# A change to a kernel

A Trainium2 kernel in Tile. Each change is traced through the code before it is run; then its result is given, and at the end why.

## The inputs

The reference program's inputs, by name, type and shape:

~~~text
x: float32 [2, 512, 256]
ctx_1024: float32 [2, 1024, 256]
mask_BxS2_if0: int32 [2, 1024]
g_xattn: float32 [4]
g_ffn: float32 [4]
L0_xattn_Wk: float32 [256, 256]
L0_xattn_bk: float32 [256]
L0_xattn_Wv: float32 [256, 256]
L0_xattn_bv: float32 [256]
L0_xattn_Wq: float32 [256, 256]
L0_xattn_bq: float32 [256]
L0_xattn_Woff: float32 [80, 256]
L0_xattn_boff: float32 [80]
L0_xattn_Wo: float32 [256, 256]
L0_xattn_bo: float32 [256]
L0_ffn_rhs: float32 [256, 256]
L1_xattn_Wq: float32 [16, 256, 8]
L1_xattn_Wk: float32 [16, 256, 8]
L1_xattn_Wv: float32 [16, 256, 8]
L1_xattn_Wo: float32 [128, 256]
L1_ffn_Wg: float32 [256, 8]
L1_ffn_bg: float32 [8]
L1_ffn_W1: float32 [8, 256, 1024]
L1_ffn_W2: float32 [8, 1024, 256]
L2_xattn_Wq: float32 [256, 256]
L2_xattn_bq: float32 [256]
L2_xattn_Wk: float32 [256, 256]
L2_xattn_bk: float32 [256]
L2_xattn_Wv: float32 [256, 256]
L2_xattn_bv: float32 [256]
L2_xattn_Wo: float32 [256, 256]
L2_xattn_bo: float32 [256]
L2_ffn_w1_w: float32 [1024, 256]
L2_ffn_w1_s: float32 [1024]
L2_ffn_w2_w: float32 [1024, 256]
L2_ffn_w2_s: float32 [1024]
L2_ffn_h1_w: float32 [1024, 1024]
L2_ffn_h1_s: float32 [1024]
L2_ffn_h2_w: float32 [1024, 1024]
L2_ffn_h2_s: float32 [1024]
L2_ffn_w3_w: float32 [256, 1024]
L2_ffn_w3_s: float32 [256]
L3_xattn_Wq: float32 [256, 32]
L3_xattn_bq: float32 [32]
L3_xattn_Wk: float32 [256, 32]
L3_xattn_bk: float32 [32]
L3_xattn_Wv: float32 [256, 32]
L3_xattn_bv: float32 [32]
L3_xattn_Wo: float32 [32, 256]
L3_xattn_bo: float32 [256]
L3_ffn_W_r: float32 [256, 256]
L3_ffn_W_k: float32 [256, 256]
L3_ffn_W_v: float32 [256, 256]
L3_ffn_mu_r: float32 [256]
L3_ffn_mu_k: float32 [256]
~~~

## The kernel

This version passes the check below. Parts that the changes do not touch are left out, as marked.

~~~python
from contextlib import ExitStack
import numpy as np
import concourse.bacc as bacc
import concourse.bass as bass
import concourse.tile as tile
from concourse import mybir
from concourse.bass import ts
from concourse.bass_utils import run_bass_kernel_spmd
from concourse.masks import make_identity
from concourse._compat import with_exitstack
# ... lines 11 to 16 stand in the diff
P = 128
B, S, D = 2, 512, 256
M = 1024
T = B * S
NB = T // P
BPB = S // P
DC = D // P
NH0, NK, HD0 = 16, 5, 16
NSMP = NH0 * NK
HID = 1024
HC = HID // P
NE = 8
CAP = 192
HCAP = CAP // 2
LN_EPS = 1e-5
MAGIC = 12582912.0
ROWS = {
    "g": 8, "boff": 80, "bq0": 256, "bo0": 256, "bg": 8,
    "bo2": 256, "w3s": 256, "bo3": 256,
}
COLS = {
    "bk0": 2, "bv0": 2, "bq0": 2, "heads": 64, "bq2": 4, "bk2": 2, "bv2": 2, "bv3": 1, "bk3": 1, "w1s": 8, "w2s": 8, "h1s": 8, "h2s": 8,
    "bq3": 2, "mur": 2, "muk": 2, "ends": 28,
}
def _offsets(sizes):
    at, out = 0, {}
    for name, n in sizes.items():
        out[name] = slice(at, at + n)
        at += n
    return out, at
ROW_AT, NROW = _offsets(ROWS)
COL_AT, NCOL = _offsets(COLS)
def ts_(i, n):
    return slice(i * n, (i + 1) * n)
def _bc(ap, shape):
    return ap.broadcast_to(shape)
class _Net:
    def __init__(self, ctx: ExitStack, tc: tile.TileContext, d, out):
# ... lines 55 to 60 left out
        self.sm = pool("sm", 3)
        self.pss = pool("pss", 2, space=bass.MemoryType.PSUM)
        self.ps1 = pool("ps1", 4, space=bass.MemoryType.PSUM)
        self.dram = pool("dram", 1, space=bass.MemoryType.DRAM)
        self.flip = 0
    def after_layer_0(self):
        self.big = self.ctx.enter_context(self.tc.tile_pool(name="big", bufs=1))
    def wide(self, name):
        return lambda shape: self.big.tile(shape, F32, tag="wide", name=name, bufs=4)
    def copy(self, out, in_):
        self.flip ^= 1
        if self.flip:
            self.nc.scalar.copy(out, in_)
        else:
            self.nc.vector.tensor_copy(out, in_)
    def row(self, name):
        return self.rows[:, ROW_AT[name]]
    def col(self, name):
        return self.cols[:, COL_AT[name]]
    def weight(self, name, k, n, pool, tag, **kw):
        w = pool.tile([P, k // P, n], F32, tag=tag, name=f"w_{name}", **kw)
        self.nc.sync.dma_start(w, self.d[name].rearrange("(c p) n -> p c n", p=P))
        return w
    def setup(self):
# ... lines 85 to 94 left out
        self.ones = self.const.tile([P, P], F32, name="ones")
        nc.vector.memset(self.ones, 1.0)
        self.tg = self.const.tile([P, 8], F32, name="tg")
    def load_context(self, half, b):
        for dc in range(DC):
            at = b * M + half * S
            self.nc.sync.dma_start(
                self.ctxT[:, dc, b, ts(half, S)], self.d["ctxT"][ts(dc, P), at : at + S]
# ... lines 103 to 106 left out
    def statistics(self, blocks=range(NB), in_order=False):
        nc = self.nc
        stay = self.tc.keep_in_program_order if in_order else lambda i: i
        st = self.sm.tile([P, NB, 6], F32, tag="st", name="st")
        mv = self.sm.tile([P, NB, 2], F32, tag="mv", name="mv")
# ... lines 112 to 114 left out
        rs = self.sm.tile([P, NB], F32, tag="rs", name="rs")
# ... lines 116 to 122 left out
        nb = self.sm.tile([P, NB], F32, tag="nb", name="nb")
        at = slice(blocks.start, blocks.stop)
        nc.vector.scalar_tensor_tensor(
            nb[:, at], mean[:, at], -1.0, rs[:, at], ALU.mult, ALU.mult
        )
        return mean, rs, nb
    def normalized(self, n, stats, h=None):
        if h is None:
            h = self.wk.tile([P, D], F32, tag="h", name="h", bufs=2)
        if len(stats) == 2:
            mean, rs = stats
            self.nc.vector.tensor_scalar(
                h, self.x[:, n, :], mean[:, n : n + 1], rs[:, n : n + 1], ALU.subtract, ALU.mult
            )
        else:
            _, rs, nb = stats
            self.nc.scalar.activation(
                h, self.x[:, n, :], AF.Identity, bias=nb[:, n : n + 1], scale=rs[:, n : n + 1]
            )
        return h
    def norm_transposed(self, blocks=range(NB), hT=None, in_order=False):
        stats = self.statistics(blocks, in_order)
        if hT is None:
            hT = self.hp.tile([P, DC, T], F32, tag="hT", name="hT")
        for n2 in range(blocks.start // 2, blocks.stop // 2):
            tp = self.ps1.tile([P, DC, 2, P], F32, tag="one", name="tp")
            for k in range(2):
                h = self.normalized(2 * n2 + k, stats)
                for dc in range(DC):
                    self.nc.tensor.transpose(tp[:, dc, k, :], h[:, ts(dc, P)], self.ident)
            self.copy(hT[:, :, ts(n2, 2 * P)], tp.rearrange("p c k t -> p c (k t)"))
        return hT
    def gated(self, bias, gate):
        t = self.wk.tile([P, D], F32, tag="bias", name="bias", bufs=1)
        self.nc.gpsimd.tensor_scalar(t, bias, self.tg[:, gate : gate + 1], None, ALU.mult)
# ... lines 158 to 161 left out
    def residual(self, n, ps, gate):
        nc = self.nc
        nc.vector.scalar_tensor_tensor(
            self.x[:, n, :], ps, self.tg[:, gate : gate + 1], self.x[:, n, :], ALU.mult, ALU.add
        )
    def project_out(self, n, o, width, w, gate, bank, copy):
# ... lines 168 to 174 left out
        copy(oT[:cp, :ncc, :], tp[:cp, :ncc, :])
        ps = bank(D)
# ... lines 177 to 180 left out
        self.residual(n, ps, gate)
    def sampled_attention(self):
        nc, tc = self.nc, self.tc
        with ExitStack() as ctx:
            lp = ctx.enter_context(tc.tile_pool(name="l0", bufs=1))
            self.ctx0 = lp.tile([P, DC, T], F32, name="ctx0")
            bad = lp.tile([P, 1], I32, name="bad")
            ln = lp.tile([P, 4, B], F32, name="ln")
            hT = self.hp.tile([P, DC, T], F32, tag="hT", name="hT")
            with tc.tile_pool(name="l0w", bufs=1) as wp:
                wq, wo = self.window_attention(lp, wp, hT, ln, bad)
            flag = nc.values_load(bad[0:1, 0:1], min_val=0, max_val=1)
            with tc.If(flag != 0):
                self.gathered_attention(hT, wq, ln)
            for n in range(NB):
                ps = self.ps1.tile([P, D], F32, tag="one", name="pso0")
# ... lines 197 to 202 left out
    def lengths(self, ln, mi):
        nc = self.nc
        mf = self.sm.tile([P, B, M // P], F32, tag="mf", name="mf")
        self.tc.keep_in_program_order(nc.vector.tensor_copy(mf, mi))
        ms = self.sm.tile([P, B], F32, tag="ms", name="ms")
        nc.vector.tensor_reduce(ms, mf, AX.X, ALU.add)
        pm = self.ps1.tile([P, B], F32, tag="one", name="pm")
        nc.tensor.matmul(pm, lhsT=self.ones, rhs=ms, start=True, stop=True)
# ... lines 211 to 216 left out
    def positions(self, lp):
        NS = NB * NSMP
        ii = lp.tile([P, NS], I32, tag="pr", bufs=6, name="ii")
# ... lines 220 to 226 left out
    def projected(self, w, c, b, src, tag="one"):
        ps = self.ps1.tile([P, S], F32, tag="one", name="pkv")
        for dc in range(DC):
            self.nc.tensor.matmul(
                ps, lhsT=w[:, dc, ts(c, P)], rhs=src[dc], start=(dc == 0), stop=(dc == DC - 1)
            )
        return ps
    def window_attention(self, op, lp, hT, ln, bad):
# ... lines 235 to 237 left out
        wq = self.weight("wqT0", D, D, op, "wq")
        wk = self.weight("wkT0", D, D, lp, "wk")
# ... lines 240 to 242 left out
        woff = self.weight("woffT0", D, NSMP, lp, "woff")
        first = ROW_AT["boff"].stop
        nc.sync.dma_start(self.rows[:, :first], self.d["rows"][:first].partition_broadcast(P))
        mask = self.sm.tile([P, B, M // P], I32, tag="mi", name="mi")
        nc.sync.dma_start(mask, self.d["mask"].rearrange("b (p c) -> p b c", p=P))
        warm = self.sm.tile([P, 1], F32, tag="ms", name="warm")
        tc.keep_in_program_order(nc.scalar.activation(warm, self.ones[:, :1], AF.Sqrt))
        self.load_context(0, 1)
        wv = self.weight("wvT0", D, D, lp, "wv")
# ... lines 252 to 256 left out
        ends = self.col("ends").rearrange("p (c b n) -> p c b n", c=DC, b=B)
        rT = self.weight("rhsT", D, D, lp, "rhsT")
        context = self.context_1(lp)
        next(context)
        wo = self.weight("woT0", D, D, op, "wo")
        heads = self.col("heads").rearrange("p (c h) -> p c h", c=DC)
        KW = lp.tile([P, DC, B, 520], F32, name="KW")
        VW = lp.tile([P, DC, B, 520], F32, name="VW")
        def inside(to, w, bias, b, c):
            ps = self.projected(w, c, b, [self.ctxT[:, dc, b, :S] for dc in range(DC)])
            nc.scalar.activation(
                to[:, c, b, 5 : 5 + S], ps, AF.Identity, bias=self.col(bias)[:, c : c + 1]
            )
        def edges(to, w, bias):
            ps = self.ps1.tile([P, DC, B, 7], F32, tag="one", name="edge")
            for c in range(DC):
# ... lines 273 to 277 left out
                for at, n in ((0, 5), (5, 2)):
                    nc.scalar.activation(
                        to[:, c, :, at + (at > 0) * S : at + (at > 0) * S + n],
                        ps[:, c, :, at : at + n], AF.Identity,
                        bias=self.col(bias)[:, c : c + 1],
                    )
        qT = lp.tile([P, DC, T], F32, name="qT0")
        def query(b, c):
            ps = self.projected(wq, c, b, [hT[:, dc, ts(b, S)] for dc in range(DC)])
            nc.scalar.activation(
                qT[:, c, ts(b, S)], ps, AF.Identity, bias=self.col("bq0")[:, c : c + 1]
            )
        self.norm_transposed(range(BPB), hT, in_order=True)
# ... lines 291 to 295 left out
        self.norm_transposed(range(BPB, NB), hT, in_order=True)
        edges(KW, wk, "bk0")
        shift = lp.tile([P, 5], F32, name="shift")
        for j, c in enumerate((2.0, 1.0, 0.0, -1.0, 0.5)):
# ... lines 300 to 311 left out
        A = lp.tile([P, NB, W, NH0], F32, name="A")
        nc.gpsimd.memset(A[:, :, NK:, :], 0.0)
        def between(n):
            for _ in range(n):
                next(context, None)
        def scores(b, sT):
            ps = [self.ps1.tile([P, S], F32, tag="one", name=f"ps0{w4}") for w4 in range(2)]
            for c in range(DC):
                q2 = _bc(qT[:, c, ts(b, S)].unsqueeze(1), [P, 2, S])
                for w4 in range(2):
                    for w2 in range(2):
                        w = 4 * w4 + 2 * w2
                        k = KW[:, c, b, w : w + S]
                        two = bass.AP(
# ... lines 326 to 328 left out
                        nc.vector.tensor_tensor(pr, q2, two, ALU.mult)
                        for i in range(2):
                            r = 32 * (2 * w2 + i)
# ... lines 332 to 336 left out
            for w4 in range(2):
                nc.scalar.copy(sT[:, w4, :], ps[w4])
            yield
        def by_token(sT):
            s = self.pss.tile([P, BPB, 2, 4, 32], F32, tag="sc", name="s0")
# ... lines 342 to 348 left out
            tp = self.ps1.tile([P, BPB, P], F32, tag="one", name="tpA")
# ... lines 350 to 354 left out
        def values(b, pool_adds):
            n = 1 if pool_adds else 2
            acc, due = [], []
            def sums():
                c, odd, pvs = due.pop()
                if odd == 0:
                    acc.append(self.ps1.tile([P, S], F32, tag="one", name="acc"))
# ... lines 362 to 372 left out
                    pw = [self.pss.tile([P, 2, S], F32, tag="sc", name="pw0") for _ in range(2)]
# ... lines 374 to 434 left out
        ps = self.ps1.tile([P, B], F32, tag="one", name="pcnt")
        nc.tensor.matmul(ps, lhsT=self.ones, rhs=fine[:, :B], start=True, stop=True)
# ... lines 437 to 453 left out
    def near_locations(self, lp, b, qT, woff, ln, pos, bp, below, shift, hat, fine):
        nc = self.nc
        N5 = BPB * NSMP
        ps = self.ps1.tile([P, BPB, NSMP], F32, tag="one", name="poff")
# ... lines 458 to 468 left out
        at = slice(b * N5, (b + 1) * N5)
        scale = lambda to, fr: nc.vector.tensor_scalar(
# ... lines 471 to 495 left out
    def window_weights(self, lp, b, s, hat, A):
# ... lines 497 to 501 left out
        sc, t = new("sc0", N5), new("sc1", N5)
        sw = s.rearrange("p n a w h -> p n (a w) h")
        for j in range(4):
            to = sc if j == 0 else t
# ... lines 506 to 512 left out
        flat = [P, N5 // NK, NK]
        nc.vector.tensor_reduce(mx, by_head(sc), AX.X, ALU.max)
        nc.vector.tensor_tensor(by_head(sc), by_head(sc), _bc(mx.unsqueeze(2), flat), ALU.subtract)
        nc.scalar.activation(sc, sc, AF.Exp, scale=0.5 * HD0**-0.5)
# ... lines 517 to 522 left out
        for j in range(4):
            at = A[:, b * BPB : (b + 1) * BPB, j : j + NK, :].rearrange("p n w h -> p n h w")
# ... lines 525 to 531 left out
    def gathered_attention(self, hT, wq, ln):
        nc, tc = self.nc, self.tc
        with ExitStack() as ctx:
# ... lines 535 to 540 left out
            for b in range(B):
                for j in range(M // P):
                    ps = self.pss.tile([P, 2, 512], F32, tag="sc", name="pkv")
# ... lines 544 to 552 left out
                    kv = lp.tile([P, NH0, 2, 32], F32, tag="kv", bufs=2, name="kv")
# ... lines 554 to 568 left out
                ps = self.ps1.tile([P, D], F32, tag="one", name="pq")
# ... lines 570 to 576 left out
            HB = NH0 // 2
            HS = HB * NK
# ... lines 579 to 596 left out
                tp = self.ps1.tile([P, DC, P], F32, tag="one", name="tpg")
# ... lines 598 to 614 left out
            ps = self.ps1.tile([P, NSMP], F32, tag="one", name="poff")
# ... lines 616 to 658 left out
        for w, at in ((wa, 0.0), (wb, -1.0)):
# ... lines 660 to 672 left out
    def sampled_block(self, l2, g, wa, wb, q, o, HB, HS):
        nc = self.nc
        kv = l2.tile([P, HS, 32], F32, tag="kvi", name="kvi")
# ... lines 676 to 687 left out
        sc = self.sm.tile([P, HB, NK], F32, tag="sc0", name="sc0")
# ... lines 689 to 692 left out
        nc.scalar.activation(sc, sc, AF.Exp, scale=HD0**-0.5)
# ... lines 694 to 722 left out
        tp = self.ps1.tile([P, DC, D], BF16, tag="one", name="tpr")
# ... lines 724 to 729 left out
        ps = self.ps1.tile([P, D], F32, tag="one", name="prs")
# ... lines 731 to 745 left out
        nc.vector.tensor_reduce(la, h4, AX.X, ALU.max, apply_absolute_value=True)
        nc.vector.tensor_scalar(la, la, 1e-12, 1.0 / 127.0, ALU.max, ALU.mult)
        nc.vector.reciprocal(lr, la)
        tp = self.pss.tile([P, BPB, DC, P], BF16, tag="sc", name="tpq")
# ... lines 750 to 757 left out
        ps = self.pss.tile([P, BPB, D], F32, tag="sc", name="pi8")
# ... lines 759 to 787 left out
    def keys(self, name, w, c, n, HD, bias, staged):
        nc = self.nc
        heads = slice(c * P // HD, c * P // HD + n // HD)
        for b in range(B):
            for t in range(M // 512):
                ps = self.ps1.tile([P, 512], F32, tag="one", name="pk")
# ... lines 794 to 806 left out
                at = b * M + t * 512
# ... lines 808 to 812 left out
                ps = self.ps1.tile([P, n], F32, tag="one", name="pv")
# ... lines 814 to 825 left out
    def context_1(self, lp):
# ... lines 827 to 830 left out
        v1 = [lp.tile([P, 512], F32, name=f"v1st{k}") for k in range(2)]
# ... lines 832 to 836 left out
        def to(b, j, ps):
# ... lines 838 to 842 left out
            at = ts(b * (M // P) + j, P)
# ... lines 844 to 847 left out
    def context_2(self):
# ... lines 849 to 852 left out
        V = [self.big.tile([P, M // P, 512], F32, tag=f"v{b}", name=f"V{b}") for b in range(B)]
        own = [self.own_columns(v.rearrange("p j c -> p (j c)"), 16) for v in V]
        def to(b, j, ps):
# ... lines 856 to 862 left out
    def loaded_keys(self, name, H, HD):
        nc = self.nc
        KT = []
        for g in range(H // 4):
            k = self.wide("KT")([P, B, M])
            nc.gpsimd.memset(k, 0.0)
            for h in range(4):
                nc.sync.dma_start(
                    k[32 * h : 32 * h + HD + 1].rearrange("r b m -> r (b m)"),
                    self.kd[name][4 * g + h],
                )
            KT.append(k)
        return KT
    def loaded_values(self, name, H):
        V = []
        for b in range(B):
            v = self.big.tile([P, M // P, H * 32], F32, tag=f"v{b}", name=f"V{b}")
            self.nc.sync.dma_start(
                v, self.vd[name][ts(b, M)].rearrange("(j p) c -> p j c", p=P)
            )
            V.append(v)
        return V
    def attention(
        self, name, KT, V, H, HD, scale, gate, before, bq=None, bv=None, bo=None, aside=None
    ):
# ... lines 888 to 897 left out
        banks = [self.ps1.tile([P, S], F32, tag="one", name=f"bank{k}") for k in range(4)]
# ... lines 899 to 901 left out
        hT = self.hp.tile([P, DC, T], F32, tag="hT", name="hT")
# ... lines 903 to 951 left out
        nms = [
            self.sm.tile([P, BPB, 4, 32], F32, tag=f"nms{k}", name=f"nms{k}", bufs=1)
# ... lines 954 to 958 left out
        N = len(groups)
# ... lines 960 to 962 left out
        part, augmented, later, out = {}, {}, [], {}
        def largest(u, ring=False):
# ... lines 965 to 967 left out
            if s == 0:
                part[n] = self.sm.tile([P, BPB, 2, 4], F32, tag="part", name="part", bufs=2)
            if ring:
                sc = [bank(512), bank(512)]
            else:
                both = self.pss.tile([P, 2, 512], F32, tag="sc", name="scores")
                sc = [both[:, 0, :], both[:, 1, :]]
# ... lines 975 to 980 left out
            to = part[n][:, k, half, 2 * pair : 2 * pair + 2]
# ... lines 982 to 1010 left out
        def values(n, j, e, at_end):
# ... lines 1012 to 1018 left out
            if j == 0:
                part["oT"] = self.big.tile([P, S], F32, tag="avT", name="avT", bufs=2)
# ... lines 1021 to 1024 left out
                t = self.big.tile([P, S], F32, tag="avj", name="avj", bufs=2)
                nc.scalar.copy(t, po)
                nc.gpsimd.tensor_tensor(part["oT"], part["oT"], t, ALU.add)
        def divided(n):
            b, g = groups[n]
            oT = part["oT"]
            if g == 0:
                out[b] = self.big.tile([P, BPB, HV], F32, tag="o4", name="o4", bufs=2)
# ... lines 1033 to 1037 left out
            rc = self.sm.tile([P, BPB, 4], F32, tag="rc", name="rc", bufs=2)
# ... lines 1039 to 1047 left out
        def finished(b, k):
            copy = self.copy if b else nc.vector.tensor_copy
            self.project_out(b * BPB + k, out[b][:, k, :], HV, wo, gate, bank, copy)
# ... lines 1051 to 1057 left out
        def up_to(u, lead=False):
            nonlocal ahead
            while ahead < min(u, N * NU):
                largest(ahead, lead and ahead // 2 % 2 == 1)
                ahead += 1
                if ahead % NU == 0:
                    later.append([2, augment, ahead // NU - 1])
                yield
        for k, _ in enumerate(up_to(LEAD, True)):
            run_later()
            if k % 2:
                next(second, None)
# ... lines 1070 to 1076 left out
        for n in range(N):
            b, g = groups[n]
            for j in range(NU // 2):
                at_end = ahead >= N * NU
                if at_end and not started:
                    started = True
                    for k in range(BPB):
                        later.append([2 + 3 * k, finished, 0, k])
                e = self.big.tile([P, 4, S], F32, tag="e", name="e", bufs=4)
                if at_end:
                    run_later()
                    sT = {h: bank(S) for h in range(2)}
                    both = self.pss.tile([P, 2, S], F32, tag="sc", name="sT")
# ... lines 1090 to 1097 left out
                later.append([LAG, values, n, j, e, at_end])
            later.append([LAG + 2, divided, n])
            if b and g == G - 1:
                warm = self.sm.tile([P, 1], F32, tag="ms", name="warm")
                self.tc.keep_in_program_order(
                    nc.scalar.activation(warm, self.ones[:, :1], AF.Sqrt)
                )
                for k in range(BPB):
                    later.append([LAG + 3, finished, b, k])
        while later:
            run_later()
    def moe_ffn(self, gate):
        nc, d = self.nc, self.d
        wg = self.weight("wg", D, NE, self.sm, "wg", bufs=1)
        def load(e):
            w1 = self.wide("w1e")([P, DC, HID])
            nc.sync.dma_start(w1, d["W1"][e].rearrange("(c p) n -> p c n", p=P))
            w2 = self.wide("w2e")([P, HC, D])
            nc.sync.dma_start(w2, d["W2"][e].rearrange("(c p) n -> p c n", p=P))
            return w1, w2
        ws = {e: load(e) for e in range(2)}
        V, values, keys = self.context_2()
        for _ in range(3):
            next(values)
        stats = self.statistics()
        rows = self.big.tile([P, NB, D], F32, tag="q", name="rows_h")
        hT = self.hp.tile([P, DC, T], F32, tag="hT", name="hT")
        for n2 in range(NB // 2):
            tp = self.ps1.tile([P, DC, 2, P], F32, tag="one", name="tp")
            for k in range(2):
                n = 2 * n2 + k
                nc.vector.tensor_scalar(
                    rows[:, n, :], self.x[:, n, :], stats[0][:, n : n + 1], stats[1][:, n : n + 1],
                    ALU.subtract, ALU.mult,
# ... lines 1132 to 1134 left out
            self.copy(hT[:, :, ts(n2, 2 * P)], tp.rearrange("p c k t -> p c (k t)"))
        p, dest, some, many = self.gates(gate, hT, wg, values)
        sent = []
        for n in range(NB):
            sent.append(
# ... lines 1140 to 1146 left out
            for other in sent[:-1]:
                self.tc.declare_no_dep(sent[-1].ins, other.ins, reason="rows to different places")
        xes = {}
        def fetch(e, eng):
            xes[e] = self.big.tile([HCAP, 2, D], F32, tag="avT", name="xe", bufs=2)
# ... lines 1152 to 1166 left out
        flag = nc.values_load(many[0:1, 0:1], min_val=0, max_val=1)
        with self.tc.If(flag != 0):
            self.all_experts(hT, p)
        def arrive(e):
            xe = xes[e]
            tp = self.ps1.tile([P, DC, 2, HCAP], F32, tag="one", name="tpx")
# ... lines 1173 to 1178 left out
            self.copy(xeT, tp.rearrange("p c t s -> p c (t s)"))
            return xeT
        def hidden(xeT, w1):
            h1 = self.big.tile([P, HC, CAP], F32, tag="e", name="h1", bufs=4)
            for fp in range(HC // 4):
                ps = self.pss.tile([P, 2, 2, 256], F32, tag="sc", name="ph1")
                for k in range(4):
                    for dc in range(DC):
                        nc.tensor.matmul(
                            ps[:, k // 2, k % 2, :CAP], lhsT=w1[:, dc, ts(4 * fp + k, P)],
                            rhs=xeT[:, dc, :], start=(dc == 0), stop=(dc == DC - 1),
                        )
                for k2 in range(2):
                    to, fr = h1[:, 4 * fp + 2 * k2 : 4 * fp + 2 * k2 + 2, :], ps[:, k2, :, :CAP]
                    if k2:
                        nc.vector.tensor_scalar(to, fr, 0.0, None, ALU.max)
                    else:
                        nc.scalar.activation(to, fr, AF.Relu)
            return h1
        def leave(e, h1, w2):
            for t in range(2):
                ps = self.ps1.tile([HCAP, D], F32, tag="one", name="py")
                for fc in range(HC):
                    nc.tensor.matmul(
                        ps, lhsT=h1[:, fc, ts(t, HCAP)], rhs=w2[:, fc, :],
                        start=(fc == 0), stop=(fc == HC - 1),
                    )
                y = self.big.tile([HCAP, D], F32, tag="avj", name="ye", bufs=2)
                self.copy(y, ps)
                nc.scalar.dma_start(self.yg[e * CAP + t * HCAP : e * CAP + (t + 1) * HCAP], y)
        before = None
        for e in range(NE):
# ... lines 1211 to 1213 left out
            h1 = hidden(xeT, ws[e][0])
            if before is not None:
                leave(*before)
            before = (e, h1, ws[e][1])
            if e + 1 < NE and e + 1 not in ws:
                ws[e + 1] = load(e + 1)
        leave(*before)
        KT = self.loaded_keys("l2", 16, 16)
        def rest(blocks, bank):
            y = self.big.tile([P, BPB, D], F32, tag="e", name="yn", bufs=4)
            for k, n in enumerate(blocks):
# ... lines 1225 to 1230 left out
            for k, n in enumerate(blocks):
# ... lines 1232 to 1236 left out
        return KT, V, rest
    def gates(self, gate, hT, wg, other):
        nc = self.nc
        ps = self.ps1.tile([P, NB, NE], F32, tag="one", name="plg")
        for n in range(NB):
            for dc in range(DC):
                nc.tensor.matmul(
                    ps[:, n, :], lhsT=hT[:, dc, ts(n, P)], rhs=wg[:, dc, :],
                    start=(dc == 0), stop=(dc == DC - 1),
                )
        for _ in range(6):
            next(other)
        sh = [P, NB, NE]
        new = lambda k, shape, dt=F32: self.sm.tile(shape, dt, tag=f"gt{k}", name=f"gt{k}", bufs=1)
        p, r, q = new(0, sh), new(1, [P, NB]), new(2, sh)
        nc.vector.tensor_tensor(p, ps, _bc(self.row("bg").unsqueeze(1), sh), ALU.add)
        nc.vector.tensor_reduce(r, p, AX.X, ALU.max)
        nc.vector.tensor_tensor(p, p, _bc(r.unsqueeze(2), sh), ALU.subtract)
        nc.scalar.activation(p, p, AF.Exp)
        nc.vector.tensor_reduce(r, p, AX.X, ALU.add)
# ... lines 1257 to 1259 left out
        nc.vector.tensor_reduce(r, p, AX.X, ALU.max)
        nc.vector.tensor_tensor(q, p, _bc(r.unsqueeze(2), sh), ALU.is_equal)
        nc.vector.tensor_tensor(q, q, _bc(rk.unsqueeze(1), sh), ALU.mult)
        nc.vector.tensor_reduce(r, q, AX.X, ALU.max)
# ... lines 1264 to 1269 left out
        flat = lambda t: t.rearrange("p n e -> p (n e)")
        pr = self.ps1.tile([P, NB, NE], F32, tag="one", name="prk")
        nc.tensor.matmul(flat(pr), lhsT=self.upper, rhs=flat(q), start=True, stop=False)
        nc.tensor.matmul(flat(pr), lhsT=self.ones, rhs=flat(qc[:, :NB, :]), start=False, stop=True)
        pd = self.ps1.tile([P, NB + 1, NE], F32, tag="one", name="pd")
        nc.tensor.matmul(flat(pd[:, :NB, :]), lhsT=self.ones, rhs=flat(p), start=True, stop=True)
        nc.tensor.matmul(pd[:, NB, :], lhsT=self.ones, rhs=qc[:, NB, :], start=True, stop=True)
        for _ in range(2):
            next(other)
        t, own, home = new(6, sh), new(7, [P, NB]), new(8, [P, NB])
        nc.vector.tensor_tensor(t, q, pr, ALU.mult)
        nc.vector.tensor_reduce(own, t, AX.X, ALU.add)
        nc.vector.tensor_tensor(t, q, _bc(self.first.unsqueeze(1), sh), ALU.mult)
        nc.vector.tensor_reduce(home, t, AX.X, ALU.add)
        nc.vector.tensor_tensor(home, home, own, ALU.add)
        nc.vector.tensor_scalar(own, own, float(CAP), None, ALU.is_ge)
        t2, dest = new(9, [P, NB]), new(10, [P, NB], I32)
        nc.vector.tensor_tensor(t2, self.behind, home, ALU.subtract)
        nc.vector.tensor_tensor(t2, t2, own, ALU.mult)
        nc.vector.tensor_tensor(dest, home, t2, ALU.add)
        dn, some, mx = new(4, [P, NE]), new(11, [P, NB]), new(12, [P, 1])
        few, many = new(13, [P, 1]), new(14, [P, 1], I32)
        nc.vector.tensor_reduce(mx, pd[:, NB, :], AX.X, ALU.max)
        nc.vector.tensor_scalar(few, mx, float(CAP), None, ALU.is_le)
        nc.vector.tensor_scalar(many, mx, float(CAP), None, ALU.is_gt)
        nc.vector.tensor_reduce(dn, pd[:, :NB, :].rearrange("p n e -> p e n"), AX.X, ALU.add)
# ... lines 1296 to 1298 left out
        nc.vector.tensor_scalar(p, p, float(T), self.tg[:, gate : gate + 1], ALU.mult, ALU.mult)
        nc.vector.tensor_reduce(some, p, AX.X, ALU.add)
        nc.vector.tensor_scalar(some, some, few, None, ALU.mult)
        return p, dest, some, many
    def prepare_routing(self):
# ... lines 1304 to 1308 left out
        for to, k in ((self.xg[: NE * CAP], NE * CAP // P), (self.yg[NE * CAP :], T // P)):
            nc.sync.dma_start(
                to.rearrange("(k p) f -> p k f", p=P), _bc(zero.unsqueeze(1), [P, k, D])
# ... lines 1312 to 1316 left out
        for to, n, step, base, by in (
            (self.rank, NE, -1, NE, 0), (self.first, NE, CAP, 0, 0), (self.behind, NB, P, NE * CAP, 1)
        ):
            i = self.sm.tile([P, 8], I32, tag="ri", name="ri", bufs=1)
            nc.gpsimd.iota(i, pattern=[[step, n]], base=base, channel_multiplier=by)
            nc.vector.tensor_copy(to, i)
        self.upper = self.const.tile([P, P], F32, name="upper")
        nc.gpsimd.memset(self.upper, 1.0)
        nc.gpsimd.affine_select(
            out=self.upper, in_=self.upper, pattern=[[1, P]], compare_op=ALU.is_gt, fill=0.0,
            base=0, channel_multiplier=-1,
        )
    def all_experts(self, hT, p):
        nc, d = self.nc, self.d
        for e in range(NE):
            w1 = self.big.tile([P, DC, HID], F32, tag="e", name="w1a", bufs=4)
            nc.sync.dma_start(w1, d["W1"][e].rearrange("(c p) n -> p c n", p=P))
            w2 = self.big.tile([P, HC, D], F32, tag="e", name="w2a", bufs=4)
            nc.sync.dma_start(w2, d["W2"][e].rearrange("(c p) n -> p c n", p=P))
            for t in range(2):
                h1 = [
                    self.big.tile([P, HC // 2, 512], F32, tag="e", name=f"h1{k}", bufs=4)
                    for k in range(2)
                ]
                for fc in range(HC):
                    ps = self.ps1.tile([P, 512], F32, tag="one", name="ph1")
                    for dc in range(DC):
                        nc.tensor.matmul(
                            ps, lhsT=w1[:, dc, ts(fc, P)], rhs=hT[:, dc, ts(t, 512)],
                            start=(dc == 0), stop=(dc == DC - 1),
                        )
                    nc.scalar.activation(h1[fc // 4][:, fc % 4, :], ps, AF.Relu)
                for n in range(t * BPB, (t + 1) * BPB):
                    ps = self.ps1.tile([P, D], F32, tag="one", name="py")
                    for fc in range(HC):
                        nc.tensor.matmul(
                            ps, lhsT=h1[fc // 4][:, fc % 4, ts(n % BPB, P)], rhs=w2[:, fc, :],
                            start=(fc == 0), stop=(fc == HC - 1),
                        )
                    nc.vector.scalar_tensor_tensor(
# ... lines 1357 to 1433 stand in the diff
        wr = self.weight("wrT", D, D, self.big, "wide", bufs=4)
        wkk = self.weight("wkT", D, D, self.big, "wide", bufs=4)
        wv = self.weight("wvT", D, D, self.big, "wide", bufs=4)
        om = self.sm.tile([P, 2 * DC], F32, tag="om", name="om", bufs=1)
        self.tc.keep_in_program_order(
            nc.vector.tensor_scalar(om[:, :DC], self.col("mur"), -1.0, 1.0, ALU.mult, ALU.add)
        )
        nc.vector.tensor_scalar(om[:, DC:], self.col("muk"), -1.0, 1.0, ALU.mult, ALU.add)
        hT = self.norm_transposed()
        mixed = []
        for i, (mu, tag) in enumerate((("mur", "v0"), ("muk", "v1"))):
            m = self.big.tile([P, DC, B, S], F32, tag=tag, name=f"mix_{mu}")
            for dc in range(DC):
                h = hT[:, dc, :].rearrange("p (b s) -> p b s", b=B)
                nc.vector.memset(m[:, dc, :, 0:1], 0.0)
                nc.vector.tensor_scalar(
                    m[:, dc, :, 1:], h[:, :, : S - 1], om[:, i * DC + dc : i * DC + dc + 1], None,
                    ALU.mult,
                )
                nc.vector.scalar_tensor_tensor(
                    m[:, dc], h, self.col(mu)[:, dc : dc + 1], m[:, dc], ALU.mult, ALU.add
                )
            mixed.append(m.rearrange("p c b s -> p c (b s)"))
        xr, xk = mixed
        kT = self.big.tile([P, DC, T], F32, tag="q", name="kact")
        for ec in range(DC):
            ps = self.pss.tile([P, T], F32, tag="sc", name="pkm")
# ... lines 1461 to 1466 left out
            rl = self.big.tile([P, T], F32, tag="o4", name="rl", bufs=2)
            nc.scalar.activation(rl, ps, AF.Relu)
            nc.vector.tensor_tensor(kT[:, ec, :], rl, rl, ALU.mult)
        for n in range(NB):
            pr = self.ps1.tile([P, D], F32, tag="one", name="pr3")
            pv = self.ps1.tile([P, D], F32, tag="one", name="pv3")
            for ps, a, w in ((pr, xr, wr), (pv, kT, wv)):
                for dc in range(DC):
                    nc.tensor.matmul(
                        ps, lhsT=a[:, dc, ts(n, P)], rhs=w[:, dc, :],
                        start=(dc == 0), stop=(dc == DC - 1),
                    )
            sg = self.wk.tile([P, D], F32, tag="res", name="sg")
            nc.scalar.activation(sg, pr, AF.Sigmoid)
            nc.vector.tensor_tensor(sg, sg, pv, ALU.mult)
            self.residual(n, sg, gate)
            done(n)
    def run(self):
        ov = self.out.rearrange("(n p) f -> p n f", p=P)
        self.setup()
        self.sampled_attention()
        self.after_layer_0()
        kv = self.loaded_keys("l1", 16, 8), self.loaded_values("l1", 16)
        self.attention(
            "l1", *kv, 16, 8, D**-0.5, 1, lambda blocks, bank: self.int8_ffn(4, blocks),
            aside=self.prepare_routing,
# ... lines 1493 to 1500 stand in the diff
            7, lambda n: self.nc.sync.dma_start(ov[:, n, :], self.x[:, n, :])
        )
@with_exitstack
def flamingo_kernel(ctx: ExitStack, tc: tile.TileContext, d, out):
    _Net(ctx, tc, d, out).run()
def _by_32(w, heads):
    hd = w.shape[-1] // heads
    out = np.zeros((*w.shape[:-1], heads, 32), w.dtype)
    out[..., :hd] = w.reshape(*w.shape[:-1], heads, hd)
    return out.reshape(*w.shape[:-1], heads * 32)
def _layout(i):
    i = {k: np.asarray(v) for k, v in i.items()}
    by_head = lambda w: w.transpose(1, 0, 2).reshape(D, -1)
    pair = lambda k, v: np.stack(
        [k.reshape(*k.shape[:-1], 16, 16), v.reshape(*v.shape[:-1], 16, 16)], axis=-2
    ).reshape(*k.shape[:-1], 512)
    d = {
        "x": i["x"].reshape(T, D),
        "ctxT": i["ctx_1024"].transpose(2, 0, 1).reshape(D, B * M),
        "mask": i["mask_BxS2_if0"],
        "wkvT0": pair(i["L0_xattn_Wk"].T, i["L0_xattn_Wv"].T),
        "wkT0": i["L0_xattn_Wk"].T,
        "wvT0": i["L0_xattn_Wv"].T,
# ... lines 1524 to 1537 left out
        "w1T": i["L2_ffn_w1_w"].T,
        "w2T": i["L2_ffn_w2_w"].T,
        "h1T": i["L2_ffn_h1_w"].T,
        "h2T": i["L2_ffn_h2_w"].T,
# ... lines 1542 to 1546 left out
    for name, heads in (("l2", 16), ("l3", 8)):
# ... lines 1548 to 1557 left out
    cols = {
# ... lines 1559 to 1561 left out
        "w1s": i["L2_ffn_w1_s"], "w2s": i["L2_ffn_w2_s"],
        "h1s": i["L2_ffn_h1_s"], "h2s": i["L2_ffn_h2_s"],
# ... lines 1564 to 1570 left out
    at = [*range(M - 5, M), S, S + 1]
    ends = d["ctxT"].reshape(DC, P, B, M)[..., at]
# ... lines 1573 to 1594 left out
~~~

## The check

Each version is built for the chip and then run in the instruction-level simulator with its race detector on. The run must end, and the outputs must be finite and agree with the reference within bounds. A version can fail by a data race, a semaphore race, a deadlock, NaN or inf, wrong values, a read of memory that it has not written, or a refusal by the build. The simulator fills memory that was never written with NaN and refuses most reads of bytes that still belong to an earlier tile. Tile gives a tile its slot at its first write; tiles of one tag take their slots in the order in which the code first writes them, while other ready work may be reordered; a deadlock over slots is found when the kernel is built.

## Change 1, to the kernel above

~~~diff
--- before.py
+++ after.py
@@ -11,6 +11,7 @@
 F32 = mybir.dt.float32
 I32 = mybir.dt.int32
 BF16 = mybir.dt.bfloat16
+U16 = mybir.dt.uint16
 AF = mybir.ActivationFunctionType
 ALU = mybir.AluOpType
 AX = mybir.AxisListType
@@ -1357,77 +1358,149 @@
                         self.x[:, n, :], ps, p[:, n, e : e + 1], self.x[:, n, :],
                         ALU.mult, ALU.add,
                     )
-    def ternary_ffn(self, gate):
-        nc = self.nc
-        w1 = self.weight("w1T", D, HID, self.big, "wide", bufs=4)
-        w2 = self.weight("w2T", D, HID, self.big, "wide", bufs=4)
+    def ternary_ffn(self, gate, loads):
+        nc, d = self.nc, self.d
+        w12 = self.big.tile([P, 2, DC, HID], F32, tag="v0", name="w12")
+        for k in range(2):
+            nc.sync.dma_start(w12[:, k], d[f"w{k + 1}T"].rearrange("(c p) n -> p c n", p=P))
+        NW = 2 + 2 * HC
+        low = self.sm.tile([P, NW], F32, tag="low", name="low", bufs=1)
+        seen = iter(range(NW))
+        def upper(w):
+            k = next(seen)
+            flat = w.rearrange("p c n -> p (c n)").bitcast(U16)
+            nc.vector.tensor_reduce(
+                low[:, k : k + 1], flat.rearrange("p (n two) -> p n two", two=2)[:, :, 0],
+                AX.X, ALU.max,
+            )
+            return w.bitcast(BF16).rearrange("p c (n two) -> p c n two", two=2)[:, :, :, 1]
+        def split(g, to, r):
+            hi, mid, lo = to
+            nc.scalar.copy(hi, g)
+            nc.vector.tensor_tensor(r, g, hi, ALU.subtract)
+            nc.scalar.copy(mid, r)
+            nc.vector.tensor_tensor(lo, r, mid, ALU.subtract)
         hT = self.norm_transposed()
-        def pairs(name):
-            t = [
-                self.big.tile([P, 2, T], F32, tag="e", name=f"{name}{k}", bufs=4)
-                for k in range(HC // 2)
-            ]
-            return lambda c, at: t[c // 2][:, c % 2, at]
-        def halves(name):
-            t = [self.big.tile([P, HC, 512], F32, tag=f"v{k}", name=f"{name}{k}") for k in range(2)]
-            return lambda c, at: t[at.start // 512][:, c, at.start % 512 : at.start % 512 + at.stop - at.start]
-        h1 = pairs("hid1")
+        parts = self.big.tile([P, 3, DC, T], BF16, tag="v1", name="hTs")
+        for n2 in range(NB // 2):
+            at = ts(n2, 2 * P)
+            r = self.big.tile([P, DC, 2 * P], F32, tag="avj", name="rest", bufs=2)
+            split(hT[:, :, at], [parts[:, i, :, at] for i in range(3)], r)
+        def stored(tags, name):
+            tiles = []
+            for i, part in enumerate(tags):
+                tiles.append([])
+                for k, (tag, bufs, n) in enumerate(part):
+                    t = self.big.tile([P, n, T], BF16, tag=tag, name=f"{name}{i}{k}", bufs=bufs)
+                    tiles[-1] += [t[:, c] for c in range(n)]
+            return lambda i, c, at: tiles[i][c][:, at]
+        e2 = [("e", 4, HC // 2)] * 2
+        h1 = stored((e2, e2, [("q", 1, HC)]), "hid1")
+        def product(ps, w, oc, src, chunks):
+            for c in range(chunks):
+                for i in range(3):
+                    for t in range(2):
+                        nc.tensor.matmul(
+                            ps[:, ts(t, 512)], lhsT=w[:, c, ts(oc, P)], rhs=src(i, c, ts_(t, 512)),
+                            start=(c == 0 and i == 0), stop=(c == chunks - 1 and i == 2),
+                        )
+        def keep(dst, oc, at, make):
+            g = self.big.tile([P, 512], F32, tag="avT", name="g", bufs=2)
+            make(g)
+            r = self.big.tile([P, 512], F32, tag="avj", name="rest", bufs=2)
+            split(g, [dst(i, oc, at) for i in range(3)], r)
+        w1, w2 = upper(w12[:, 0]), upper(w12[:, 1])
         for oc in range(HC):
             pa = self.pss.tile([P, T], F32, tag="sc", name="pa")
             pb = self.pss.tile([P, T], F32, tag="sc", name="pb")
             for ps, w in ((pa, w1), (pb, w2)):
-                for dc in range(DC):
-                    for t in range(2):
-                        nc.tensor.matmul(
-                            ps[:, ts(t, 512)], lhsT=w[:, dc, ts(oc, P)], rhs=hT[:, dc, ts(t, 512)],
-                            start=(dc == 0), stop=(dc == DC - 1),
-                        )
-            si = self.big.tile([P, T], F32, tag="o4", name="si", bufs=2)
+                product(ps, w, oc, lambda i, c, at: parts[:, i, c, at], DC)
+            si = self.wide("si")([P, T])
             nc.scalar.activation(si, pa, AF.Silu, scale=self.col("w1s")[:, oc : oc + 1])
             for t in range(2):
-                nc.vector.scalar_tensor_tensor(
-                    h1(oc, ts_(t, 512)), pb[:, ts(t, 512)], self.col("w2s")[:, oc : oc + 1],
-                    si[:, ts(t, 512)], ALU.mult, ALU.mult,
-                )
-        h2 = halves("hid2")
-        self.gelu_layer("h1T", "h1s", h1, h2)
-        h3 = pairs("hid3")
-        self.gelu_layer("h2T", "h2s", h2, h3)
+                at = ts_(t, 512)
+                keep(h1, oc, at, lambda g: nc.vector.scalar_tensor_tensor(
+                    g, pb[:, at], self.col("w2s")[:, oc : oc + 1], si[:, at], ALU.mult, ALU.mult,
+                ))
+        def gelu_layer(name, scale, src, done):
+            for oc in range(HC):
+                w = self.big.tile([P, HC, P], F32, tag="o4", name="wg_h", bufs=2)
+                nc.sync.dma_start(w, d[name][:, ts(oc, P)].rearrange("(c p) n -> p c n", p=P))
+                ps = self.pss.tile([P, T], F32, tag="sc", name="pg")
+                product(ps, upper(w), 0, src, HC)
+                for t in range(2):
+                    at = ts_(t, 512)
+                    done(oc, at, lambda g: nc.scalar.activation(
+                        g, ps[:, at], AF.Gelu, scale=self.col(scale)[:, oc : oc + 1]
+                    ))
+        h2 = stored(
+            ([("v0", 1, HC)], [("v1", 1, HC)], [("wide", 4, HC // 2)] * 2), "hid2"
+        )
+        gelu_layer("h1T", "h1s", h1, lambda oc, at, make: keep(h2, oc, at, make))
+        h3 = [
+            self.big.tile([P, 2, T], F32, tag="e", name=f"hid3{k}", bufs=4) for k in range(HC // 2)
+        ]
+        gelu_layer("h2T", "h2s", h2, lambda oc, at, make: make(h3[oc // 2][:, oc % 2, at]))
+        most = self.sm.tile([P, 1], F32, tag="most", name="most", bufs=1)
+        nc.vector.tensor_reduce(most, low, AX.X, ALU.max)
+        sums = self.ps1.tile([P, 1], F32, tag="one", name="psl")
+        nc.tensor.matmul(sums, lhsT=self.ones, rhs=most, start=True, stop=True)
+        more = self.sm.tile([P, 1], I32, tag="more", name="more", bufs=1)
+        nc.vector.tensor_scalar(more, sums, 0.0, None, ALU.is_gt)
         w3 = self.weight("w3T", HID, D, self.big, "wide", bufs=4)
+        loaded = loads()
+        flag = nc.values_load(more[0:1, 0:1], min_val=0, max_val=1)
+        with self.tc.If(flag != 0):
+            self.any_weights(hT, h3)
         def rest(blocks, bank):
             for n in blocks:
                 ps = bank(D)
                 for c in range(HC):
                     nc.tensor.matmul(
-                        ps, lhsT=h3(c, ts_(n, P)), rhs=w3[:, c, :],
+                        ps, lhsT=h3[c // 2][:, c % 2, ts(n, P)], rhs=w3[:, c, :],
                         start=(c == 0), stop=(c == HC - 1),
                     )
                 t = self.wk.tile([P, D], F32, tag="res", name="tw3")
                 nc.vector.tensor_tensor(t, ps, self.row("w3s"), ALU.mult)
                 self.residual(n, t, gate)
                 yield
-        return rest
-    def gelu_layer(self, name, scale, src, dst):
-        nc = self.nc
-        OW = 2 * P
-        for og in range(HID // OW):
-            w = self.wide("wg_h")([P, HC, OW])
-            nc.sync.dma_start(
-                w, self.d[name][:, ts(og, OW)].rearrange("(c p) n -> p c n", p=P)
-            )
-            for k in range(2):
-                oc = 2 * og + k
-                ps = self.pss.tile([P, T], F32, tag="sc", name="pg")
-                for c in range(HC):
-                    for t in range(2):
-                        nc.tensor.matmul(
-                            ps[:, ts(t, 512)], lhsT=w[:, c, ts(k, P)], rhs=src(c, ts_(t, 512)),
-                            start=(c == 0), stop=(c == HC - 1),
-                        )
-                for t in range(2):
+        return loaded, rest
+    def any_weights(self, hT, h3):
+        nc, d = self.nc, self.d
+        N = 2 * P
+        def load(name, chunks, oc, tag):
+            w = self.big.tile([P, chunks, P], F32, tag=tag, name="wf", bufs=2)
+            nc.sync.dma_start(w, d[name][:, ts(oc, P)].rearrange("(c p) n -> p c n", p=P))
+            return w
+        def product(w, src, chunks):
+            ps = self.ps1.tile([P, N], F32, tag="one", name="pf")
+            for c in range(chunks):
+                nc.tensor.matmul(
+                    ps, lhsT=w[:, c, :], rhs=src(c), start=(c == 0), stop=(c == chunks - 1)
+                )
+            return ps
+        f1 = self.wide("f1")([P, HC, N])
+        for k in range(T // N):
+            at = ts_(k, N)
+            for oc in range(HC):
+                pa, pb = (
+                    product(load(f"w{i}T", DC, oc, "avT"), lambda c: hT[:, c, at], DC)
+                    for i in (1, 2)
+                )
+                si = self.big.tile([P, N], F32, tag="avj", name="sif", bufs=2)
+                nc.scalar.activation(si, pa, AF.Silu, scale=self.col("w1s")[:, oc : oc + 1])
+                nc.vector.scalar_tensor_tensor(
+                    f1[:, oc, :], pb, self.col("w2s")[:, oc : oc + 1], si, ALU.mult, ALU.mult
+                )
+            f2 = self.big.tile([P, HC, N], F32, tag="q", name="f2")
+            for name, scale, src, dst in (
+                ("h1T", "h1s", lambda c: f1[:, c, :], lambda oc: f2[:, oc, :]),
+                ("h2T", "h2s", lambda c: f2[:, c, :], lambda oc: h3[oc // 2][:, oc % 2, at]),
+            ):
+                for oc in range(HC):
+                    ps = product(load(name, HC, oc, "o4"), src, HC)
                     nc.scalar.activation(
-                        dst(oc, ts_(t, 512)), ps[:, ts(t, 512)], AF.Gelu,
-                        scale=self.col(scale)[:, oc : oc + 1],
+                        dst(oc), ps, AF.Gelu, scale=self.col(scale)[:, oc : oc + 1]
                     )
     def channel_mix_ffn(self, gate, done):
         nc = self.nc
@@ -1493,8 +1566,9 @@
         )
         *kv, rest = self.moe_ffn(5)
         self.attention("l2", *kv, 16, 16, 0.25, 2, rest, "bq2", "bv2", "bo2")
-        rest = self.ternary_ffn(6)
-        kv = self.loaded_keys("l3", 8, 4), self.loaded_values("l3", 8)
+        kv, rest = self.ternary_ffn(
+            6, lambda: (self.loaded_keys("l3", 8, 4), self.loaded_values("l3", 8))
+        )
         scale = float(np.float32(1.0) / np.sqrt(np.float32(32.0)))
         self.attention("l3", *kv, 8, 4, scale, 3, rest, "bq3", "bv3", "bo3")
         self.channel_mix_ffn(
~~~

### Trace

1. Inventory of the diff.
 - Hunk 1 adds the dtype name `U16`.
 - Hunk 2a: `ternary_ffn` loads `w12` into tag `v0`, and adds `low` [P,18], the `upper` view and `split`.
 - Hunk 2b: `parts` (bf16, tag `v1`) and `stored` h1 (tags `e`, `q`). `product` issues three matmuls per chunk and bank, and `keep` uses `avT` and `avj`. `si` moves from `o4` to `wide`.
 - Hunk 2c: `gelu_layer` becomes local, with weights in `o4`. h2 goes to `v0`, `v1` and `wide`, h3 to `e`.
 - Hunk 2d: `most`, `sums` (PSUM tag `one`), `more`, `w3`, then `loads()`, a flag and an `If` around `any_weights`.
 - Hunk 3: `run` takes `kv, rest` from `ternary_ffn`.

2. Slot sizes per partition.
 - `w12` is 2·2·1024·4 = 16 KiB, and `V0` of `context_2` is 8·512·4 = 16 KiB.
 - `parts` is 3·2·1024·2 = 12 KiB, under the 16 KiB of `v1`. h2's `v0` and `v1` tiles are 8·1024·2 = 16 KiB each.
 - Bf16 `e` and `wide` tiles with n=4 are 8 KiB, equal to `e` [P,4,S] F32 and `wide` [P,B,M] F32.
 - `o4` gets 8·128·4 = 4 KiB, which the old `si` already needed. `avT` and `avj` get 2 KiB, as `avT` [P,S] does.
 - Tag `q` gets 16 KiB, while the printed uses `rows_h` and `kact` are 8 KiB. Attention's use is left out. `bq2` has 4 columns, which hints at [P,4,T] = 16 KiB. Growth is therefore 0 or 8 KiB, and the total cannot be formed from the printed lines.

3. Does `low` have an unwritten column? `NW = 2 + 2 * HC` = 18. `upper` is called twice for `w12`, then 8 times in each of two gelu layers: k = 0, 1, 2..9, 10..17. All 18 are written before `tensor_reduce(most, low...)`, and `next(seen)` never runs out.

4. Does the view pick the right half? A little-endian F32 word as two u16 values has index 0 low and index 1 high. `[:, :, 0]` is reduced and `[:, :, :, 1]` is used as bf16. When all low halves are zero, the high half is the exact weight. The reduce takes U16 and writes F32. Maxima up to 65535 are exact in VectorE's fp32. The lhsT slice [P,128] steps 2 elements from a 2-byte offset; the Trainium skill's SBUF page allows a bf16 operand at any multiple of its element size. `w12[:, k]` is contiguous over c and n, so the flattening is legal.

5. Numerics of `split`. hi = bf16(g), r = g-hi, mid = bf16(r), lo = r-mid rounded to bf16. Three 8-bit significands cover fp32's 24 bits. For `parts`, the shapes are [P,2,256] for g, hi and r alike, and n2 = 0..3 covers columns 0..1023. The products with the weights are accumulated in fp32, so the results stay near the old ones.

6. PSUM accumulation in `product`. `ps` is [P,1024] F32, so t=0 and t=1 are separate 2 KiB banks. With chunks=2, each bank receives (c,i) = (0,0) with start, (0,1), (0,2), (1,0), (1,1), then (1,2) with stop. With chunks=8 there are 24 matmuls, start only on the first. The two groups that are open at once lie in different banks, so one start cannot clear the other's bits. `pa` and `pb` occupy the two `pss` slots. The next `pa` waits for the Silu read, and the next `pb` for both `keep` calls. Neither read needs later PE work.

7. Could late-binding lambdas take a wrong `at`, `ps` or `si`? `keep` calls `make(g)` at once, and the gelu `done` either calls `keep` or `make` at once. In `any_weights` the generator is unpacked immediately, and `src(c)` is called inside `product`. The `h2T` lambda reads the current `at` of the same trip. No stale value arises.

8. Slots of `e` and `q`. h1 first writes are i0k0 and i1k0 at oc=0, and i0k1 and i1k1 at oc=4, which makes four live tiles in four slots. `q` holds the lo part. h3k0 is first written in gelu layer 2, after layer 1 has finished reading h1. No h1 reader depends on h3, so no cycle forms. Columns 0..3 map to k0 and 4..7 to k1, and every (i, c, half) is written by `keep` before layer 1 reads it.

9. `v0` and `v1`. The order on `v0` is l2's V, `w12`, h2 hi, then l3's V; on `v1` it is l2's V, `parts`, h2 mid, then l3's V. The last reader of `w12` and `parts` is the oc=7 product. h2's first write follows the h1T oc=0 product, which needs all of h1. l3's V waits for the end of layer 2. Each predecessor is finished by earlier code.

10. `wide`, four slots. The order is si×8, h2 lo k0 and k1, w3, KT0, KT1, f1. Each si dies at its own `keep`. h2 lo dies after layer 2. At the `If`, the live tiles are w3, KT0 and KT1, which leaves exactly one slot for `f1` [P,8,256] F32 = 8 KiB. `loaded_keys("l3", 8, 4)` makes 8//4 = 2 tiles, so the fourth slot is really free. A fifth live tile would have stuck; there is none before `f1` ends.

11. Inside `any_weights`, T//N = 4 trips.
 - `avT` holds weights of 1 KiB and `avj` holds `sif` of 1 KiB. `o4` holds 4 KiB weights and `q` holds f2 of 8 KiB. All have finished holders by then: h1 lo in `q`, `wg_h` in `o4`.
 - f1 is rewritten in the next trip after the h1T products have read it, a WAR dependency that Tile tracks.
 - f2 is allocated again each trip in one slot and its last reader is the h2T loop, so trip k+1 can take it.
 - h3 is overwritten in full, columns 0..255 up to 768..1023. hT stays live until here, and attention's new hT comes later in the code.

12. The flag. `most` is [P,1], and ones·most gives a sum that is positive if any low half is nonzero. `more` is I32 from `is_gt`, hence 0 or 1, within `min_val=0, max_val=1`. `sums` is read from PSUM by VectorE, which is allowed. Whichever way the branch goes, h3 is valid: it is fully written before it, and F32 formulas replace it inside.

13. Hunk 3. `loaded` is a pair (KT, V), so `*kv` unpacks as before. `rest` reads `h3[c // 2][:, c % 2, ts(n, P)]`, a [P,128] F32 lhsT, with F32 `w3`. Operand dtypes match in every matmul of the change: bf16 with bf16 in `ternary_ffn`'s `product`, F32 with F32 elsewhere. VectorE's mixed F32/bf16 inputs are converted to its fp32 compute.

14. Weighing. No cycle, unwritten read or mismatched index came out of the steps. The riskiest new access is `f1` taking the fourth `wide` slot inside the `If` while w3 and two KT tiles stay live; `self.big.tile(shape, F32, tag="wide", name=name, bufs=4)` with only two KT tiles closes it. What remains is the possible growth of tag `q` and how the builder treats the strided bitcast views. The forecast is a pass.

Verdict before the run: it passes the check (chance of passing: 80 in 100).

### Result

The version passed the check. It also gave the right result on a Trainium2 chip.

## Why change 1 passed

A near version deadlocked:

~~~text
DeadlockException: Deadlock detected!
Tile mix_mur_13073 (needed by I-13074, InstMemset from kernel.py::1525) is waiting for a slot of tag 'v0' of pool 'big' (bufs=1); all of that tag's slots are held by V0_10737.
Tile mix_muk_13080 (needed by I-13081, InstMemset from kernel.py::1525) is waiting for a slot of tag 'v1' of pool 'big' (bufs=1); all of that tag's slots are held by V1_10739.
Tile f1_10756 (needed by I-10755, BassTileConditionalBlock from kernel.py::1457) is waiting for a slot of tag 'wide' of pool 'big' (bufs=4); only 3 of that tag's slots are held (by KT_10725, KT_10731, w_w3T_10723), but this control-flow block can't start until as many are free as its body uses.
[cut]
~~~

From that version to this one (the hunks that bear on the fault; 4 others are left out):

~~~diff
--- before.py
+++ after.py
@@ -1484,7 +1480,7 @@
                 )
             return ps
+        f1 = self.wide("f1")([P, HC, N])
         for k in range(T // N):
             at = ts_(k, N)
-            f1 = self.wide("f1")([P, HC, N])
             for oc in range(HC):
                 pa, pb = (
~~~

The place most likely to break is the `wide` tag around `with self.tc.If(flag != 0):`. At that point `w3T` and the two `KT` tiles hold three of four slots. They are read only after the block, so none can be freed before it.

The message states the deciding rule: the control-flow block "can't start until as many are free as its body uses". In the near version `f1 = self.wide("f1")([P, HC, N])` stood inside `for k in range(T // N)`. It therefore made 1024/256 = 4 tiles in the body. With `bufs=4`, the body evidently asked for more than the single free slot (likely all four, though the message prints no count). The block waited on tiles whose readers come after it, and `mix_mur` and `mix_muk` waited behind `V0` and `V1`.

This version makes `f1` once, before the loop. The body needs one `wide` slot and one is free. Rewriting `f1` each trip is an ordinary WAR dependency that Tile tracks.

`f2` is still made per trip, but `q` has one slot, whose former holder, the low part of `h1`, is dead. The body's `avT`, `avj` and `o4` tiles likewise find only finished holders. The four other hunks between the two versions are not printed. The printed part of the message names no tile of the tags `e`, `q`, `o4`, `avT` or `avj`.

The trace in hindsight. The forecast was right. Step 10 decided it: w3 and two `KT` tiles leave one `wide` slot, and `f1` needs one. It counted `f1` once, as the code has it, but did not say that the block reserves its body's slots before starting, nor that a tile made per trip would need more. Step 11 saw `f2` made per trip and justified it by reuse between trips, short of that rule; one slot in `q` makes it hold. Step 2 left the growth of `q` open and guessed from `bq2`; the pass settles that the space fits. Step 14's doubt about the strided bitcast views is settled too: they build, and the chip result was right.

To carry over. When a change adds tiles inside a Tile `If`, count for each tag how many tiles the whole body makes, loop trips included but no more than the tag's `bufs`, against the slots not held by earlier tiles that are used in or after the block. A tile made once before the inner loop counts once.
